# A change to a kernel

A Trainium2 kernel in raw Bass. Each change is traced through the code before it is run; then its result is given, and at the end why.

## The inputs

From the reference program:

~~~python
kernel_name = 'mk_sandwich_d1_jaxref_r8_9ef7e9'
~~~

The reference program's inputs, by name, type and shape:

~~~text
L0_attn_x: float32 [16, 512, 128]
L0_attn_w_qkv: float32 [384, 128]
L0_attn_b_qkv: float32 [384]
L0_attn_w_g1: float32 [8, 128]
L0_attn_b_g1: float32 [8]
L0_attn_w_g2: float32 [128, 8]
L0_attn_b_g2: float32 [128]
L0_attn_w_out: float32 [128, 128]
L0_attn_b_out: float32 [128]
L0_attn_ln_g: float32 [128]
L0_attn_ln_b: float32 [128]
L0_ffn_router_w: float32 [8, 128]
L0_ffn_rg: float32 [8, 128, 512]
L0_ffn_ru: float32 [8, 128, 512]
L0_ffn_rd: float32 [8, 512, 128]
L0_ffn_sg: float32 [128, 1024]
L0_ffn_su: float32 [128, 1024]
L0_ffn_sd: float32 [1024, 128]
~~~

## The kernel

This version passes the check below. Parts that the changes do not touch are left out, as marked.

~~~python
from contextlib import ExitStack
import concourse.bass as bass
from concourse import mybir
ALU = mybir.AluOpType
ACT = mybir.ActivationFunctionType
AX = mybir.AxisListType
F32 = mybir.dt.float32
F32R = mybir.dt.float32r
BF16 = mybir.dt.bfloat16
U32 = mybir.dt.uint32
ts = bass.ts
ds = bass.ds
P = 128
H = 128
LN_EPS = 1e-5
RMS_EPS = 1.1920929e-07
HEAD_DIM = 8
def build(nc, x, w_qkv_t, b_qkv, b_qkv_t, w_g1, b_g1, w_g2_t, b_g2, w_out_t, b_out, ln_g, ln_b,
          router_t, rg, ru, rd, sg, su, sd, out):
    B, N, _ = x.shape
    J = N // P
    E = rg.shape[0]
    IR = rg.shape[2]
    IS = sg.shape[1]
    CR = IR // P
    CS = IS // P
    CAP = max(int(1.25 * B * N / E), 1)
    SLOTS = E * CAP
    BLOCKS = [(a, min(N, CAP - a)) for a in range(0, CAP, N)]
    NBLK = len(BLOCKS)
    K = 2
    LAG = 3
    RING = 4
    slot_x = nc.dram_tensor("slot_x", [SLOTS, H], F32, kind="Internal").ap()
    slot_y = nc.dram_tensor("slot_y", [SLOTS + 1, H], F32, kind="Internal").ap()
    with ExitStack() as ctx:
        def sb(name, shape, dt=F32):
            return ctx.enter_context(nc.sbuf_tensor(name, shape, dt))
        def sem(name):
            return ctx.enter_context(nc.semaphore(name))
        bank = [ctx.enter_context(nc.psum_tensor(f"bank{i}", [P, 512], F32)) for i in range(8)]
        passed = sem("passed")
        def alone(eng):
            eng.sem_inc(passed, 1)
        def need(eng, s, count):
            if not isinstance(count, int) or count > 0:
                eng.wait_ge(s, count)
# ... lines 48 to 59 left out
        def expert_loads(e):
            return [(raw[:, 0:IR], rg[ds(e, 1)].rearrange("e p i -> p (e i)")),
                    (raw[:, IR:2 * IR], ru[ds(e, 1)].rearrange("e p i -> p (e i)")),
                    (raw[:, 2 * IR:3 * IR].rearrange("p (c h) -> p c h", h=H),
                     rd[ds(e, 1)].rearrange("e (c p) h -> p (e c) h", p=P))]
        rd_sum = sb("rd_sum", [P, IR // P])
        w_summed, w_centred = sem("w_summed"), sem("w_centred")
        def centre_rd(v, e):
            w = raw[:, 2 * IR:3 * IR].rearrange("p (c h) -> p c h", h=H)
            v.wait_ge(w_in, e * 48 + 48)
            v.reduce_sum(rd_sum[:, :], w, AX.X).then_inc(w_summed, 1)
            v.wait_ge(w_summed, e + 1)
            v.scalar_tensor_tensor(out=w, in0=rd_sum[:, :].rearrange("p (c o) -> p c o", o=1)
                                   .broadcast_to([P, CR, H]), scalar=-1.0 / H, in1=w,
                                   op0=ALU.mult, op1=ALU.add).then_inc(w_centred, 1)
        with ExitStack() as c1:
            def sb1(name, shape, dt=F32):
                return c1.enter_context(nc.sbuf_tensor("a_" + name, shape, dt))
# ... lines 78 to 97 left out
            ones_row = sb1("ones_row", [1, P])
            ones_r = sb1("ones_r", [1, P], F32R)
            wr = sb1("wr", [P, E])
            wr_hi = sb1("wr_hi", [P, E], F32R)
            wr_lo = sb1("wr_lo", [P, E], F32R)
            head_mask = sb1("head_mask", [P, H])
            identb = sb1("identb", [P, P], BF16)
            before = sb1("before", [P, P], BF16)
            onesb = sb1("onesb", [P, P], BF16)
            expert_id = sb1("expert_id", [P, J * E])
            expert_base = sb1("expert_base", [P, J * E])
            st = sb1("st", [P, J * 6])
            mv = sb1("mv", [P, J * 2])
            ve = sb1("ve", [P, 2 * J])
            rs = sb1("rs", [P, 2 * J])
            ve_o = sb1("ve_o", [P, J])
            rs_o = sb1("rs_o", [P, J])
            xn = sb1("xn", [P, N])
            xn_t = sb1("xn_t", [P, N])
            q_t = sb1("q_t", [P, N])
            ek_t = sb1("ek_t", [P, N])
            ek = sb1("ek", [P, N])
            tg = [sb1(f"tg{q}", [P, N]) for q in range(2)]
            kmax = sb1("kmax", [P, 1])
            kbias = sb1("kbias", [P, 1])
# ... lines 123 to 178 left out
            S = {n: sem(n) for n in names}
# ... lines 180 to 182 left out
            SCATTERS = 16 * K * J
            SHARED_1 = B // 2
            FILLS = SLOTS * H // P // 1024 + 1
# ... lines 186 to 190 left out
            def over_features(t):
                return t.rearrange("p (j o) -> p j o", o=1).broadcast_to([P, J, H])
            def steps(fori, step):
                for i in range(4):
                    step(i // 2, i, i % 2)
                with fori(2, B // 2 - 1) as h:
                    step(h, h * 2, 0)
                    step(h, h * 2 + 1, 1)
                for i in range(B - 2, B + 2):
                    step(i // 2, i, i % 2)
            def stages(i):
                if not isinstance(i, int):
                    return (True,) * 7
                return i < B, 1 <= i <= B, i >= 2, i >= 2, i + 1 < B, i + 2 < B, i >= 3
# ... lines 205 to 216 left out
                def load_x(i, q):
                    sp.dma_start(res[:, ds(i * N, N)],
                                 x[ds(i, 1)].rearrange("b (p j) h -> p (b j h)", p=P)).then_inc(x_in[q], 16)
# ... lines 220 to 227 left out
                def next_x(i, q):
                    sp.wait_ge(S["mv1"], i - 1)
                    load_x(i, q)
# ... lines 231 to 243 left out
            def _(g):
# ... lines 245 to 267 left out
                def power(dst, src, ready, done, n, width):
                    g.wait_ge(S[ready], n + 1)
                    g.tensor_tensor(dst[:, 0:width], src[:, 0:width], mhalf[:, 0:width], ALU.pow).then_inc(S[done], 1)
                def low(m, c):
                    g.wait_ge(S["hhi"], m * CS + c + 1)
                    need(g, S["down"], m * CS + c - RING + 1)
                    g.tensor_tensor(h_lo[c % RING][:, :], hid[c % 2], h_hi[c % RING][:, :].bitcast(F32),
                                    ALU.subtract).then_inc(S["hlo_odd"], 1)
                def scatter(q, cs):
                    for c in cs:
                        g.indirect_dma_start(
                            out=slot_x, out_offset=bass.IndirectOffsetOnAxis(ap=slot_now[q][:, c:c + 1], axis=0),
                            in_=tile_of(xf[q], c % J), in_offset=None,
                            bounds_check=SLOTS - 1, oob_is_err=False).then_inc(scattered[q], 16)
                def step(h, i, q):
                    attend, project, route, share, ahead, moments, routed = stages(i)
                    if isinstance(i, int) and i == 3:
                        g.wait_ge(S["filled"], 16 * FILLS)
                    if routed:
                        g.wait_ge(S["slot_now"], i - 2)
                        alone(g)
                        scatter(1 - q, range(0, 2))
                    if routed and not (isinstance(i, int) and i > B):
                        low(h - 1 - (1 - q), 4 * (1 - q) + 3)
                    if routed:
                        scatter(1 - q, range(2, 5))
                    if project:
                        power(rs3, ve3, "ve3", "rs3", i - 1, J)
                    if routed:
                        scatter(1 - q, range(5, 8))
                    if share and not (isinstance(i, int) and i >= B):
                        low(h - 1, 4 * q + 1)
                    if project:
                        power(rs4, ve4, "ve4", "rs4", i - 1, J)
                    if attend:
                        power(rs_o, ve_o, "ve_o", "rs_o", i, J)
                    power(rs, ve, "ve12", "rs12", i + 2, 2 * J)
                g.wait_ge(S["ident"], 7)
                for b in range(2):
                    power(rs, ve, "ve12", "rs12", b, 2 * J)
                steps(g.Fori, step)
                g.wait_ge(S["slot_now"], B)
                scatter((B - 1) % 2, range(K * J))
                for q in range(2):
                    g.wait_ge(scattered[q], SCATTERS * B // 2)
            @block.scalar
            def _(act):
                def copy(dst, src):
                    return nc.scalar.activation(dst, src, ACT.Copy)
                def squares_of(ready, n, ssq, done, scratch):
                    act.wait_ge(S[ready], n + 1)
                    for j in range(J):
                        o = nc.scalar.activation(tile_of(scratch, j), tile_of(oy_ps, j), ACT.Square,
                                                 accum_out=ssq[:, j:j + 1])
                    o.then_inc(S[done], 1)
                def silu(m, c):
                    act.wait_ge(S["gate"], m * CS + c + 1)
                    need(act, S["hid"], m * CS + c)
                    nc.scalar.activation(gated, gate_ps[:, :], ACT.Silu).then_inc(S["silu"], 1)
                def high(m, c):
                    act.wait_ge(S["hid"], m * CS + c + 1)
                    need(act, S["down"], m * CS + c - RING + 1)
                    copy(h_hi[c % RING][:, :], hid[c % 2]).then_inc(S["hhi"], 1)
                def shared_out(m):
                    act.wait_ge(S["down"], m * CS + CS)
                    need(act, S["yr_ps"], m)
                    copy(y_t[:, :], sy_ps[:, :]).then_inc(S["yt"], 1)
                def shared_rows(m):
                    act.wait_ge(S["yr_ps"], m + 1)
                    copy(shared[:, ds(m * N, N)], small_ps[:, :]).then_inc(S["yr"], 1)
                def weight_tanh(r):
                    act.wait_ge(S["dls"], r + 1)
                    nc.scalar.activation(tw[:, :], dls[:, :], ACT.Tanh, scale=0.5).then_inc(S["tanh_w"], 1)
                def high_shared(k):
                    copy(s_hi[:, k * IS:(k + 1) * IS], s_raw[:, k * IS:(k + 1) * IS]).then_inc(S["s_hi_done"], 1)
                def turn_xn(b):
                    act.wait_ge(S["xnT_ps"], b + 1)
                    need(act, S["g_in"], b)
                    copy(xn_t[:, :], turn_ps[:, :]).then_inc(S["xnT"], 1)
                def step(h, i, q):
                    attend, project, route, share, ahead, moments, routed = stages(i)
                    n, r, m, c = i - 1, i - 2, h - 1, 4 * q
                    later = not (isinstance(m, int) and m == 0)
                    if attend:
                        act.wait_ge(S["kbias"], i + 1)
                        nc.scalar.activation(ek_t[:, :], kg_ps[:, :], ACT.Exp, bias=kbias[:, 0:1], scale=1.0,
                                             accum_out=ksum[:, 0:1]).then_inc(S["exp"], 1)
                    if routed:
                        high(m if q == 1 else m - 1, 3 if q == 1 else CS - 1)
                    if project:
                        act.wait_ge(S["onT_ps"], n + 1)
                        nc.scalar.activation(oa, turn_ps[:, :], ACT.Identity, bias=lnb[:, 0:1],
                                             scale=lng[:, 0:1]).then_inc(S["oa"], 1)
                    if attend:
                        act.wait_ge(S["ekT_ps"], i + 1)
                        copy(ek[:, :], small_ps[:, :]).then_inc(S["ek"], 1)
                    if routed:
                        weight_tanh(r - 1)
                    if attend:
                        act.wait_ge(S["g_in"], i + 1)
                        nc.scalar.activation(tg[q][:, :], kg_ps[:, :], ACT.Tanh, bias=bg_half[:, 0:1],
                                             scale=0.5).then_inc(S["tanh_g"], 1)
                    if isinstance(i, int) and i == 0:
                        for k in range(2):
                            act.wait_ge(s_in[k], 16)
                            high_shared(k)
                    if share:
                        silu(m, c)
                    if project:
                        squares_of("y_ps", n, ssq_y, "ssq_y", ek_t)
                    if route:
                        act.wait_ge(S["lgt_ps"], r + 1)
                        copy(lgt[:, :], kg_ps[0:E, :]).then_inc(S["lgt"], 1)
# ... lines 381 to 384 left out
                    if share:
                        high(m, c)
                        silu(m, c + 1)
                    if ahead:
# ... lines 389 to 421 left out
            def _(v):
# ... lines 423 to 426 left out
                v.memset(takenb[:, :], 0.0).then_inc(S["setup_dve"], 1)
                v.memset(ve[:, :], 1.0).then_inc(S["setup_dve"], 1)
                def res_tile(b, j):
                    return res[:, ds(b * N + j * H, H)]
                def centre_sd():
                    w = s_raw[:, 2 * IS:3 * IS].rearrange("p (c h) -> p c h", h=H)
                    v.wait_ge(s_in[2], 16)
                    v.reduce_sum(sd_sum[:, :], w, AX.X).then_inc(S["sd_sums"], 1)
                    v.wait_ge(S["sd_sums"], 1)
                    v.scalar_tensor_tensor(out=w, in0=sd_sum[:, :].rearrange("p (c o) -> p c o", o=1)
                                           .broadcast_to([P, CS, H]), scalar=-1.0 / H, in1=w,
                                           op0=ALU.mult, op1=ALU.add).then_inc(S["sd_centred"], 1)
                def low_shared(k):
                    v.wait_ge(S["s_hi_done"], k + 1)
                    v.tensor_tensor(s_lo[:, k * IS:(k + 1) * IS], s_raw[:, k * IS:(k + 1) * IS],
                                    s_hi[:, k * IS:(k + 1) * IS].bitcast(F32), ALU.subtract).then_inc(S["s_lo_done"], 1)
                    v.wait_ge(S["s_lo_done"], k + 1)
                def hidden(m, c):
                    v.wait_ge(S["silu"], m * CS + c + 1)
                    v.wait_ge(S["up"], m * CS + c + 1)
                    need(v, S["hlo_odd" if c % 2 else "hlo_even"], m * (CS // 2) + c // 2)
                    v.tensor_tensor(hid[c % 2], gated, up_ps[:, :], ALU.mult).then_inc(S["hid"], 1)
                def low(m, c):
                    v.wait_ge(S["hhi"], m * CS + c + 1)
                    need(v, S["down"], m * CS + c - RING + 1)
                    v.tensor_tensor(h_lo[c % RING][:, :], hid[c % 2], h_hi[c % RING][:, :].bitcast(F32),
                                    ALU.subtract).then_inc(S["hlo_odd" if c % 2 else "hlo_even"], 1)
                def stats_of_x(b, q, loads):
                    v.wait_ge(x_in[q], loads * 16)
                    alone(v)
                    for j in range(J):
                        o = v.bn_stats(st[:, 6 * j:6 * j + 6], res_tile(b, j))
                    o.then_inc(S["stats1"], 1)
                def moments_of_x(b):
                    v.wait_ge(S["stats1"], b + 1)
                    need(v, S["xn"], b)
                    alone(v)
                    for j in range(J):
                        o = v.bn_aggr(mv[:, 2 * j:2 * j + 2], st[:, 6 * j:6 * j + 6])
                    o.then_inc(S["mv1"], 1)
                    v.wait_ge(S["mv1"], b + 1)
                    return v.tensor_scalar(ve[:, 0:J], var_of(mv), LN_EPS, None, ALU.add)
                def normalise_x(b):
                    v.wait_ge(S["rs12"], b + 1)
                    need(v, S["aT_ps"], b)
                    for j in range(J):
                        o = v.tensor_scalar(tile_of(xn, j), res_tile(b, j), mean_of(mv, j), rs[:, j:j + 1],
                                            ALU.subtract, ALU.mult)
                    o.then_inc(S["xn"], 1)
                def weights_of(r):
                    v.wait_ge(S["tanh_w"], r + 1)
                    v.tensor_scalar(wts[:, ds(r * K * J, J)], tw[:, :], 0.5, 0.5, ALU.mult, ALU.add)
                    v.tensor_scalar(wts[:, ds(r * K * J + J, J)], tw[:, :], -0.5, 0.5, ALU.mult,
                                    ALU.add).then_inc(S["wts"], 1)
                def logit_distance(r):
                    v.wait_ge(S["dl"], r + 1)
                    v.wait_ge(S["rs12"], r + 5)
                    v.tensor_tensor(dls[:, :], dl[:, :], rs[:, J:2 * J], ALU.mult).then_inc(S["dls"], 1)
                def sum_slots(r):
                    v.wait_ge(S["picked"], r + 1)
                    v.tensor_reduce(slotf[:, :], picked[:, :].rearrange("p (c e) -> p c e", e=E), AX.X,
                                    ALU.add).then_inc(S["slotf"], 1)
                def write_slots(r, q):
                    v.wait_ge(S["slotf"], r + 1)
                    v.tensor_scalar(slot_now[q][:, :], slotf[:, :], float(SLOTS), None,
                                    ALU.add).then_inc(S["slot_now"], 1)
                    v.tensor_scalar(slots[:, ds(r * K * J, K * J)], slotf[:, :], float(SLOTS), None,
                                    ALU.add).then_inc(S["slots"], 1)
                def step(h, i, q):
                    attend, project, route, share, ahead, moments, routed = stages(i)
                    n, r, m, c = i - 1, i - 2, h - 1, 4 * q
                    if attend:
                        v.wait_ge(S["k_in"], i + 1)
                        v.tensor_reduce(kmax[:, :], kg_ps[:, :], AX.X, ALU.max, negate=True).then_inc(S["kmax"], 1)
                    if attend:
                        v.wait_ge(S["kmax"], i + 1)
                        v.tensor_scalar(kbias[:, :], kmax[:, :], bqkv[:, 1:2], bqkv[:, 1:2], ALU.subtract,
                                        ALU.add).then_inc(S["kbias"], 1)
                    if routed:
                        logit_distance(r - 1)
                        low(m if q == 1 else m - 1, 2 if q == 1 else CS // 2 + 2)
                    if isinstance(i, int) and i > B:
                        low(m, 3)
                    if project:
                        v.wait_ge(S["oa"], n + 1)
                        v.wait_ge(S["tanh_g"], n + 1)
                        v.scalar_tensor_tensor(out=u, in0=tg[1 - q][:, :], scalar=1.0, in1=oa,
                                               op0=ALU.add, op1=ALU.mult).then_inc(S["u"], 1)
                    if attend:
                        v.wait_ge(S["exp"], i + 1)
                        v.reciprocal(rksum[:, :], ksum[:, :]).then_inc(S["rksum"], 1)
                    if routed:
                        weights_of(r - 1)
                    if attend:
                        v.wait_ge(S["aT_ps"], i + 1)
                        v.tensor_copy(a_t[:, :], small_ps[:, 0:H]).then_inc(S["aT"], 1)
                    if isinstance(i, int) and i == 2:
                        v.wait_ge(S["filled"], 16 * FILLS)
                    if share:
                        hidden(m, c)
                    if attend:
                        v.wait_ge(S["kv_ps"], i + 1)
                        v.scalar_tensor_tensor(out=kv[:, :], in0=small_ps[:, 0:H], scalar=rksum[:, 0:1],
                                               in1=bv_row[:, :], op0=ALU.mult, op1=ALU.add).then_inc(S["kvn"], 1)
                        v.wait_ge(S["kvn"], i + 1)
                        v.tensor_tensor_reduce(out=kvh[:, :], in0=kv[:, :], in1=head_mask[:, :], scale=1.0,
                                               scalar=0.0, op0=ALU.mult, op1=ALU.add,
                                               accum_out=kv_sum[:, 0:1]).then_inc(S["kvh"], 1)
                    if project:
                        v.wait_ge(S["ssq_y"], n + 1)
                        v.tensor_scalar(ve3[:, :], ssq_y[:, :], 1.0 / H, LN_EPS, ALU.mult,
                                        ALU.add).then_inc(S["ve3"], 1)
                    if attend:
                        v.wait_ge(S["kvh"], i + 1)
                        need(v, S["out_ps"], i)
                        v.scalar_tensor_tensor(out=kvm[:, :], in0=kv_sum[:, 0:1].broadcast_to([P, H]),
                                               scalar=-1.0 / H, in1=kvh[:, :], op0=ALU.mult,
                                               op1=ALU.add).then_inc(S["kvm"], 1)
                    if isinstance(i, int) and i < 2:
                        low_shared(0) if i == 0 else centre_sd()
                    if ahead:
                        normalise_x(i + 1)
                    if moments:
                        stats_of_x(i + 2, q, h + 2)
                    if route:
                        v.tensor_tensor(ms1[:, :], rs4[:, :], rs4[:, :], ALU.mult).then_inc(S["ms1"], 1)
                        v.wait_ge(S["ms1"], r + 1)
                        v.tensor_tensor(ms2[:, :], ms1[:, :], var_of(mv4), ALU.mult).then_inc(S["ms2"], 1)
                    if moments:
                        o = moments_of_x(i + 2)
                    if route:
                        v.wait_ge(S["ms2"], r + 1)
                        o = v.tensor_scalar(ve[:, J:2 * J], ms2[:, :], RMS_EPS, None, ALU.add)
                    o.then_inc(S["ve12"], 1)
                    if project:
                        v.wait_ge(S["rs3"], n + 1)
                        for j in range(J):
                            o = v.scalar_tensor_tensor(out=res_tile(n, j), in0=tile_of(oy_ps, j), scalar=rs3[:, j:j + 1],
                                                       in1=res_tile(n, j), op0=ALU.mult, op1=ALU.add)
                        o.then_inc(S["res"], 1)
                    if share:
                        hidden(m, c + 1)
                    if project:
                        v.wait_ge(S["res"], n + 1)
                        alone(v)
                        for j in range(J):
                            o = v.bn_stats(st4[:, 6 * j:6 * j + 6], res_tile(n, j))
                        o.then_inc(S["st4"], 1)
                    if share:
                        low(m, c)
                    if project:
                        v.wait_ge(S["st4"], n + 1)
                        alone(v)
                        for j in range(J):
                            o = v.bn_aggr(mv4[:, 2 * j:2 * j + 2], st4[:, 6 * j:6 * j + 6])
                        o.then_inc(S["mv4"], 1)
                    if route:
                        v.wait_ge(S["lg_ps"], r + 1)
                        v.tensor_copy(lg[:, :], kg_ps[:, 0:J * E]).then_inc(S["lg"], 1)
                    if project:
                        v.wait_ge(S["mv4"], n + 1)
                        v.tensor_scalar(ve4[:, :], var_of(mv4), LN_EPS, None, ALU.add).then_inc(S["ve4"], 1)
                    if share:
                        hidden(m, c + 2)
# ... lines 591 to 600 left out
                    if attend:
                        v.wait_ge(S["ssq_o"], i + 1)
                        v.tensor_scalar(ve_o[:, :], ssq_o[:, :], 1.0 / H, LN_EPS, ALU.mult,
                                        ALU.add).then_inc(S["ve_o"], 1)
                    if route:
                        v.wait_ge(S["top"], r + 1)
# ... lines 607 to 618 left out
                        v.wait_ge(S["oh"], r + 1)
                        v.tensor_tensor(mask[:, :], oh[:, 0:J * E], oh[:, J * E:], ALU.add).then_inc(S["mask"], 1)
                    if project:
                        v.wait_ge(S["rs4"], n + 1)
                        need(v, scattered[1 - q], SCATTERS * (h - 1 + q))
                        need(v, S["xfT_ps"], n - 1)
# ... lines 625 to 628 left out
                    if route:
                        v.wait_ge(S["mask"], r + 1)
                        v.tensor_reduce(newly[:, :], mask[:, :].rearrange("p (j e) -> p e j", e=E), AX.X,
                                        ALU.add).then_inc(S["newly"], 1)
                        v.wait_ge(S["rank_ps"], r + 1)
                        v.tensor_scalar(fits[:, :], kg_ps[:, 0:J * E], float(CAP), None, ALU.is_lt)
                        v.tensor_tensor(place[:, :], kg_ps[:, 0:J * E], expert_base[:, :],
                                        ALU.add).then_inc(S["place"], 1)
                        v.wait_ge(S["newly"], r + 1)
                        v.tensor_tensor(taken[:, :], taken[:, :], newly[:, :], ALU.add).then_inc(S["taken"], 1)
                        v.wait_ge(S["place"], r + 1)
                        v.tensor_tensor(placed[:, :], place[:, :], fits[:, :], ALU.mult).then_inc(S["placed"], 1)
                        v.wait_ge(S["taken"], r + 1)
                        v.tensor_copy(takenb[:, :], taken[:, :]).then_inc(S["takenb"], 1)
                        v.wait_ge(S["placed"], r + 1)
                        v.tensor_tensor(picked[:, :].rearrange("p (k c) -> p k c", k=K),
                                        placed[:, :].rearrange("p (o c) -> p o c", o=1).broadcast_to([P, K, J * E]),
                                        oh[:, :].rearrange("p (k c) -> p k c", k=K), ALU.mult).then_inc(S["picked"], 1)
                    if share:
                        hidden(m, c + 3)
                    if route:
                        sum_slots(r)
                    if attend:
                        v.wait_ge(S["rs_o"], i + 1)
                        need(v, S["onT_ps"], i)
                        v.tensor_tensor(jh(on), jh(oy_ps[:, :]), over_features(rs_o[:, :]),
                                        ALU.mult).then_inc(S["on"], 1)
                    if route:
                        write_slots(r, q)
                    if project:
                        v.wait_ge(S["xf_hi"], n + 1)
                        v.tensor_tensor(xf_lo[:, ds(n * N, N)], turn_ps[:, :], xf_hi[:, ds(n * N, N)].bitcast(F32),
                                        ALU.subtract).then_inc(S["xf_lo"], 1)
                v.wait_ge(S["ident"], 7)
                stats_of_x(0, 0, 1)
                moments_of_x(0).then_inc(S["ve12"], 1)
                normalise_x(0)
                stats_of_x(1, 1, 1)
                moments_of_x(1).then_inc(S["ve12"], 1)
                v.wait_ge(S["setup_act"], 2)
                v.tensor_tensor(wr_lo[:, :], wr[:, :], wr_hi[:, :].bitcast(F32), ALU.subtract).then_inc(S["setup_dve"], 1)
                v.reduce_sum(wo_sum[:, :], wo_half[:, :], AX.X).then_inc(S["wo_sums"], 1)
                v.reduce_sum(bo_sum[:, :], bo_row[:, :], AX.X).then_inc(S["wo_sums"], 1)
                v.wait_ge(S["wo_sums"], 2)
                v.scalar_tensor_tensor(out=wo_c[:, :], in0=wo_sum[:, 0:1].broadcast_to([P, H]), scalar=-1.0 / H,
                                       in1=wo_half[:, :], op0=ALU.mult, op1=ALU.add).then_inc(S["setup_dve"], 1)
                v.scalar_tensor_tensor(out=bo_c[:, :], in0=bo_sum[:, 0:1].broadcast_to([1, H]), scalar=-1.0 / H,
                                       in1=bo_row[:, :], op0=ALU.mult, op1=ALU.add).then_inc(S["bo_centred"], 1)
                v.wait_ge(S["bo_hi"], 2)
                v.tensor_tensor(bo_lo[:, :], bo_c[:, :], bo_hi[:, :].bitcast(F32),
                                ALU.subtract).then_inc(S["setup_dve"], 1)
                v.wait_ge(S["wg_psum"], 1)
                v.tensor_copy(wg[:, :], small_ps[:, 0:H]).then_inc(S["wg_copied"], 1)
                v.tensor_scalar(bg_half[:, :], small_ps[:, H:H + 1], bg2[:, 0:1], 0.5, ALU.add,
                                ALU.mult).then_inc(S["bg_ready"], 1)
                steps(v.Fori, step)
                logit_distance(B - 1)
# ... lines 686 to 690 left out
            def _(pe):
                mm = nc.tensor.matmul
                def transposes(dst, src):
                    for j in range(J):
                        o = nc.tensor.transpose(dst[:, j * P:(j + 1) * P], src[:, j * P:(j + 1) * P], ident[:, :])
                    return o
                def product(dst, wa, a_hi, a_lo, start, stop):
                    mm(dst, s_lo[:, wa:wa + P], a_hi, start=start, stop=False)
                    mm(dst, s_hi[:, wa:wa + P], a_lo, start=False, stop=False)
                    return mm(dst, s_hi[:, wa:wa + P], a_hi, start=False, stop=stop)
                def gate(m, c):
                    need(pe, S["silu"], m * CS + c)
                    product(gate_ps[:, :], c * P, xf_hi[:, ds(m * N, N)], xf_lo[:, ds(m * N, N)], True,
                            True).then_inc(S["gate"], 1)
                def up(m, c):
                    need(pe, S["hid"], m * CS + c)
                    product(up_ps[:, :], IS + c * P, xf_hi[:, ds(m * N, N)], xf_lo[:, ds(m * N, N)], True,
                            True).then_inc(S["up"], 1)
                def down(m, c):
                    pe.wait_ge(S["hlo_odd" if c % 2 else "hlo_even"], m * (CS // 2) + c // 2 + 1)
                    if c == 0:
                        need(pe, S["yt"], m)
                    product(sy_ps[:, :], 2 * IS + c * P, h_hi[c % RING][:, :], h_lo[c % RING][:, :],
                            c == 0, c == CS - 1).then_inc(S["down"], 1)
                def down_behind(m, c):
                    if c >= LAG:
                        down(m, c - LAG)
                    elif not (isinstance(m, int) and m == 0):
                        down(m - 1, CS + c - LAG)
                def shared_rows(m):
                    pe.wait_ge(S["yt"], m + 1)
                    transposes(small_ps, y_t).then_inc(S["yr_ps"], 1)
                def turn_xn(b):
                    pe.wait_ge(S["xn"], b + 1)
                    need(pe, S["oa"], b - 1)
                    need(pe, S["xnT"], b)
                    transposes(turn_ps, xn).then_inc(S["xnT_ps"], 1)
                def step(h, i, q):
                    attend, project, route, share, ahead, moments, routed = stages(i)
# ... lines 730 to 849 left out
        with ExitStack() as c2:
            def sb2(name, shape, dt=F32):
                return c2.enter_context(nc.sbuf_tensor(name, shape, dt))
            UPB = CR
            UPE = NBLK * CR
            W = CR * P
# ... lines 856 to 869 left out
            R = {n: sem(n) for n in names}
            x_in = [sem(f"r_x_in{q}") for q in range(2)]
            y_out = [sem(f"r_y_out{q}") for q in range(2)]
            PAIR = 2 * NBLK
            assert PAIR % 2 == 0 and NBLK * CR % RING == 0
            def size(k):
                return BLOCKS[k % NBLK][1]
            block = c2.enter_context(nc.Block())
            @block.sync
            def _(sp):
                def load_w(e):
                    for dst, src in expert_loads(e):
                        sp.dma_start(dst, src).then_inc(w_in, 16)
                def slot_rows(t, e, k):
                    a, n = BLOCKS[k % NBLK]
                    return t[ds(e * CAP + a, n)].rearrange("(p j) h -> p (j h)", p=P)
                def load_x(e, k):
                    sp.dma_start(xg[k % 2][:, 0:size(k)], slot_rows(slot_x, e, k)).then_inc(x_in[k % 2], 16)
                def store_y(m, k, cold):
                    sp.wait_ge(R["r_yr"], m * PAIR + k + 1)
                    sp.dma_start(slot_rows(slot_y, m * 2 + k // NBLK, k), y_rows[k % 2][:, 0:size(k)])\
                      .then_inc(y_out[k % 2], 16)
# ... lines 892 to 904 left out
                M = E // 2
# ... lines 906 to 915 left out
            def unit(m, c):
                return m * (2 * UPE) + c
            @block.scalar
            def _(act):
                def split_w(m, q, warm):
                    act.wait_ge(w_centred, m * 2 + q + 1)
                    if warm:
                        act.wait_ge(R["r_down"], unit(m - 1, (q + 1) * UPE))
                    nc.scalar.activation(w_hi[q][:, :], raw[:, :], ACT.Copy).then_inc(R["r_whi"], 1)
                def split_x(m, k, warm):
                    b = m * PAIR + k
                    act.wait_ge(R["r_xt_ps"], b + 1)
                    if warm or k >= 2:
                        act.wait_ge(R["r_up"], unit(m, (k - 1) * CR))
                    nc.scalar.activation(xt_hi[k % 2][:, 0:size(k)], xt_ps[:, 0:size(k)],
                                         ACT.Copy).then_inc(R["r_xt_hi"], 1)
                def silu(m, c, warm):
                    act.wait_ge(R["r_gate"], unit(m, c) + 1)
                    if warm or c >= 1:
                        act.wait_ge(R["r_hid"], unit(m, c))
                    n = size(c // CR)
                    nc.scalar.activation(gated[:, 0:n], gate_ps[c % 2][:, 0:n], ACT.Silu).then_inc(R["r_silu"], 1)
                def high(m, c, warm):
                    act.wait_ge(R["r_hid"], unit(m, c) + 1)
                    if warm or c >= RING:
                        act.wait_ge(R["r_down"], unit(m, c) - RING + 1)
                    n = size(c % (2 * UPE) // CR)
                    nc.scalar.activation(h_hi[c % RING][:, 0:n], hid[c % 2][:, 0:n], ACT.Copy).then_inc(R["r_hhi"], 1)
                def y_copy(m, k, warm):
                    b = m * PAIR + k
                    act.wait_ge(R["r_down"], b * CR + CR)
                    if warm or k >= 1:
                        act.wait_ge(R["r_yr_ps"], b)
                    n = size(k)
                    nc.scalar.activation(y_t[:, 0:n], y_ps[k % 2][:, 0:n], ACT.Copy).then_inc(R["r_yt"], 1)
# ... lines 951 to 975 left out
                M = E // 2
# ... lines 977 to 986 left out
                def low(m, c, warm):
                    g.wait_ge(R["r_hhi"], unit(m, c) + 1)
                    if warm or c >= RING:
                        g.wait_ge(R["r_down"], unit(m, c) - RING + 1)
                    n = size(c // CR)
                    g.tensor_tensor(h_lo[c % RING][:, 0:n], hid[c % 2][:, 0:n],
                                    h_hi[c % RING][:, 0:n].bitcast(F32), ALU.subtract).then_inc(R["r_hlo"], 1)
# ... lines 994 to 999 left out
            def _(v):
                def split_w(m, q, warm):
                    v.wait_ge(R["r_whi"], m * 2 + q + 1)
                    v.tensor_tensor(w_lo[q][:, :], raw[:, :], w_hi[q][:, :].bitcast(F32),
                                    ALU.subtract).then_inc(R["r_wlo"], 1)
                def split_x(m, k):
                    b = m * PAIR + k
                    v.wait_ge(R["r_xt_hi"], b + 1)
                    v.tensor_tensor(xt_lo[k % 2][:, 0:size(k)], xt_ps[:, 0:size(k)],
                                    xt_hi[k % 2][:, 0:size(k)].bitcast(F32), ALU.subtract).then_inc(R["r_xt_lo"], 1)
                def hidden(m, c, warm):
                    v.wait_ge(R["r_silu"], unit(m, c) + 1)
                    v.wait_ge(R["r_up"], unit(m, c) + 1)
                    if warm or c >= 2:
                        v.wait_ge(R["r_hlo"], unit(m, c) - 1)
                    n = size(c // CR)
                    v.tensor_tensor(hid[c % 2][:, 0:n], gated[:, 0:n], up_ps[c % 2][:, 0:n],
                                    ALU.mult).then_inc(R["r_hid"], 1)
                def y_copy(m, k, warm):
                    b = m * PAIR + k
                    v.wait_ge(R["r_yr_ps"], b + 1)
                    if warm or k >= 2:
                        v.wait_ge(y_out[k % 2], (m * (PAIR // 2) + k // 2) * 16)
                    n = size(k)
                    v.tensor_copy(y_rows[k % 2][:, 0:n], yr_ps[:, 0:n]).then_inc(R["r_yr"], 1)
# ... lines 1025 to 1044 left out
                M = E // 2
# ... lines 1046 to 1054 left out
            def _(pe):
                mm = nc.tensor.matmul
                def x_in_t(m, k, warm):
                    n = size(k)
                    half = m * (PAIR // 2) + k // 2
                    pe.wait_ge(x_in[k % 2], half * 16 + 16)
                    if warm or k >= 1:
                        pe.wait_ge(R["r_xt_lo"], m * PAIR + k)
                    for j in range(n // P):
                        o = nc.tensor.transpose(xt_ps[:, j * P:(j + 1) * P], xg[k % 2][:, j * P:(j + 1) * P],
                                                ident[:, :])
                    o.then_inc(R["r_xt_ps"], 1)
                def product(dst, q, wa, a_hi, a_lo, start, stop):
                    mm(dst, w_lo[q][:, wa:wa + P], a_hi, start=start, stop=False)
                    mm(dst, w_hi[q][:, wa:wa + P], a_lo, start=False, stop=False)
                    return mm(dst, w_hi[q][:, wa:wa + P], a_hi, start=False, stop=stop)
# ... lines 1071 to 1085 left out
                def down(m, c, warm):
                    k, q = c // CR, c // UPE
                    n = size(k)
                    pe.wait_ge(R["r_hlo"], unit(m, c) + 1)
                    if c % CR == 0 and (warm or k >= 2):
                        pe.wait_ge(R["r_yt"], m * PAIR + k - 1)
                    product(y_ps[k % 2][:, 0:n], q, 2 * W + (c % CR) * P, h_hi[c % RING][:, 0:n],
                            h_lo[c % RING][:, 0:n], c % CR == 0, c % CR == CR - 1).then_inc(R["r_down"], 1)
                def y_in_rows(m, k, warm):
                    b = m * PAIR + k
                    pe.wait_ge(R["r_yt"], b + 1)
                    if warm or k >= 1:
                        pe.wait_ge(R["r_yr"], b)
                    for j in range(size(k) // P):
                        o = nc.tensor.transpose(yr_ps[:, j * P:(j + 1) * P], y_t[:, j * P:(j + 1) * P],
                                                ident[:, :])
                    o.then_inc(R["r_yr_ps"], 1)
                def pair(m, first, last):
                    U = 2 * UPE
# ... lines 1105 to 1121 left out
                M = E // 2
# ... lines 1123 to 1131 left out
        with ExitStack() as c3:
            def sb3(name, shape, dt=F32):
                return c3.enter_context(nc.sbuf_tensor(name, shape, dt))
            HB = B // 2
# ... lines 1136 to 1140 left out
            KEPT, FRESH = 0, 1
# ... lines 1142 to 1152 left out
            Q = {n: sem(n) for n in names}
# ... lines 1154 to 1156 left out
            GATHERS = 16 * K * J
# ... lines 1158 to 1161 left out
            def _(sp):
                with sp.Fori(0, HB) as g:
                    for w in range(2):
                        sp.wait_ge(fin_done[w], g + 1)
                        sp.dma_start(out[ds(batch[w](g), 1)].rearrange("b (p j) h -> p (b j h)", p=P), fin[w][:, :])\
                          .then_inc(stored[w], 16)
                for w in range(2):
                    sp.wait_ge(stored[w], 16 * HB)
            @block.scalar
            def _(act):
                def copy(dst, src):
                    return nc.scalar.activation(dst, src, ACT.Copy)
                def silu(g, c):
                    act.wait_ge(Q["t_gate"], g * CS + c + 1)
                    need(act, Q["t_hid"], g * CS + c - 1)
                    nc.scalar.activation(gated[c % 2][:, :], gate_ps[c % 2][:, :], ACT.Silu).then_inc(Q["t_silu"], 1)
                def high(g, c):
                    act.wait_ge(Q["t_hid"], g * CS + c + 1)
                    need(act, Q["t_down"], g * CS + c - RING + 1)
                    copy(h_hi[c % RING][:, :], hid[c % 2][:, :]).then_inc(Q["t_hhi"], 1)
                def y_copy(g):
                    act.wait_ge(Q["t_down"], g * CS + CS)
                    need(act, Q["t_yr_ps"], g)
                    copy(y_t[:, :], y_ps[:, :]).then_inc(Q["t_yt"], 1)
                def squares_of(w, g):
                    act.wait_ge(z_done[w], g + 1)
                    for j in range(J):
                        o = nc.scalar.activation(tile_of(squares, j), tile_of(z[w], j), ACT.Square,
                                                 accum_out=ssq[w][:, j:j + 1])
                    o.then_inc(ssq_done[w], 1)
# ... lines 1192 to 1213 left out
            def _(gp):
                def gather(w, g, cs):
                    for c in cs:
                        gp.indirect_dma_start(out=tile_of(routed[w][c // J], c % J), out_offset=None, in_=slot_y,
                                              in_offset=bass.IndirectOffsetOnAxis(ap=idx[w][:, c:c + 1], axis=0),
                                              bounds_check=SLOTS, oob_is_err=False).then_inc(gathered[w], 16)
                def powers(n):
                    gp.wait_ge(Q["t_ve"], n)
                    gp.tensor_tensor(rs[:, :], ve[:, :], mhalf[:, 0:2 * J], ALU.pow).then_inc(Q["t_rs"], 1)
                def step(g, first):
                    for w in range(2):
                        gp.wait_ge(idx_set[w], g + 1)
                        if not first:
                            gp.wait_ge(z_done[w], g)
                        alone(gp)
                        gather(w, g, range(0, 2))
                        if w == KEPT and not first:
                            powers(g)
                        gather(w, g, range(2, K * J))
# ... lines 1233 to 1238 left out
            def _(v):
                def index(w, g):
                    need(v, gathered[w], g * GATHERS)
                    v.tensor_copy(idx[w][:, :], slots[:, ds(batch[w](g) * K * J, K * J)]).then_inc(idx_set[w], 1)
                def hidden(g, c):
                    v.wait_ge(Q["t_silu"], g * CS + c + 1)
                    v.wait_ge(Q["t_up"], g * CS + c + 1)
                    need(v, Q["t_hlo"], g * CS + c - 1)
                    v.tensor_tensor(hid[c % 2][:, :], gated[c % 2][:, :], up_ps[c % 2][:, :],
                                    ALU.mult).then_inc(Q["t_hid"], 1)
                def low(g, c):
                    v.wait_ge(Q["t_hhi"], g * CS + c + 1)
                    need(v, Q["t_down"], g * CS + c - RING + 1)
                    v.tensor_tensor(h_lo[c % RING][:, :], hid[c % 2][:, :], h_hi[c % RING][:, :].bitcast(F32),
                                    ALU.subtract).then_inc(Q["t_hlo"], 1)
                def mix_first(w, g):
                    v.wait_ge(gathered[w], g * GATHERS + GATHERS)
                    if w == FRESH:
                        v.wait_ge(Q["t_yr_ps"], g + 1)
                    need(v, fin_done[w], g)
                    for j in range(J):
                        part = tile_of(yr_ps, j) if w == FRESH else shared[:, ds(g * N + j * H, H)]
                        o = v.scalar_tensor_tensor(out=tile_of(z[w], j), in0=tile_of(routed[w][0], j),
                                                   scalar=wts[:, ds(batch[w](g) * K * J + j, 1)], in1=part,
                                                   op0=ALU.mult, op1=ALU.add)
                    o.then_inc(z_first[w], 1)
                def mix_second(w, g):
                    v.wait_ge(z_first[w], g + 1)
                    alone(v)
                    for j in range(J):
                        o = v.scalar_tensor_tensor(out=tile_of(z[w], j), in0=tile_of(routed[w][1], j),
                                                   scalar=wts[:, ds(batch[w](g) * K * J + J + j, 1)],
                                                   in1=tile_of(z[w], j), op0=ALU.mult, op1=ALU.add)
                    o.then_inc(z_done[w], 1)
                def variance(w, g):
                    v.wait_ge(ssq_done[w], g + 1)
                    return v.tensor_scalar(ve[:, w * J:(w + 1) * J], ssq[w][:, :], 1.0 / H, LN_EPS, ALU.mult, ALU.add)
                def final(w, g, powers):
                    v.wait_ge(Q["t_rs"], powers)
                    need(v, stored[w], g * 16)
                    alone(v)
                    for j in range(J):
                        o = v.scalar_tensor_tensor(out=tile_of(fin[w], j), in0=tile_of(z[w], j),
                                                   scalar=rs[:, w * J + j:w * J + j + 1],
                                                   in1=res[:, ds(batch[w](g) * N + j * H, H)],
                                                   op0=ALU.mult, op1=ALU.add)
                    o.then_inc(fin_done[w], 1)
# ... lines 1286 to 1314 left out
                index(KEPT, 0)
                v.memset(ve[:, :], 1.0).then_inc(Q["t_ones"], 1)
                step(0, True, False, False)
                step(1, False, True, False)
# ... lines 1319 to 1333 left out
                def product(dst, wa, a_hi, a_lo, start, stop):
                    mm(dst, s_lo[:, wa:wa + P], a_hi, start=start, stop=False)
                    mm(dst, s_hi[:, wa:wa + P], a_lo, start=False, stop=False)
                    return mm(dst, s_hi[:, wa:wa + P], a_hi, start=False, stop=stop)
                def gate_up(g, c):
                    b = batch[FRESH](g)
                    need(pe, Q["t_silu"], g * CS + c - 1)
                    a = (xf_hi[:, ds(b * N, N)], xf_lo[:, ds(b * N, N)])
                    product(gate_ps[c % 2][:, :], c * P, *a, True, True).then_inc(Q["t_gate"], 1)
                    need(pe, Q["t_hid"], g * CS + c - 1)
                    product(up_ps[c % 2][:, :], IS + c * P, *a, True, True).then_inc(Q["t_up"], 1)
                def down(g, c):
                    pe.wait_ge(Q["t_hlo"], g * CS + c + 1)
                    if c == 0:
                        need(pe, Q["t_yt"], g)
                    product(y_ps[:, :], 2 * IS + c * P, h_hi[c % RING][:, :], h_lo[c % RING][:, :],
                            c == 0, c == CS - 1).then_inc(Q["t_down"], 1)
                def y_in_rows(g):
                    pe.wait_ge(Q["t_yt"], g + 1)
                    need(pe, z_first[FRESH], g)
                    for j in range(J):
                        o = nc.tensor.transpose(yr_ps[:, j * P:(j + 1) * P], y_t[:, j * P:(j + 1) * P], ident[:, :])
                    o.then_inc(Q["t_yr_ps"], 1)
                def step(g, first):
                    for c in range(CS):
                        gate_up(g, c)
                        if c >= LAG:
                            down(g, c - LAG)
                        elif not first:
                            down(g - 1, CS + c - LAG)
                        if c == LAG and not first:
                            y_in_rows(g - 1)
# ... lines 1366 to 1372 left out
def kernel(**inputs):
# ... lines 1374 to 1399 left out
    args = [nc.dram_tensor(n, v.shape, F32, kind="ExternalInput").ap() for n, v in arrays.items()]
    out = nc.dram_tensor("out", arrays["x"].shape, F32, kind="ExternalOutput").ap()
# ... lines 1402 to 1405 left out
~~~

## The check

Each version is built for the chip and then run in the instruction-level simulator with its race detector on. The run must end, and the outputs must be finite and agree with the reference within bounds. A version can fail by a data race, a semaphore race, a deadlock, NaN or inf, wrong values, a read of memory that it has not written, or a refusal by the build. The simulator fills memory that was never written with NaN and refuses most reads of bytes that still belong to an earlier tile. The race detector takes semaphore waits and drains, with what follows from them, as order. Queue order serves between TensorE's matmuls and transposes, except in the row-tile case below; on another engine it does not order a compute instruction's write after an earlier compute instruction's read, whatever the distance. It also counts as data races, when nothing orders them, two engines on one PSUM bank and 32-partition quadrant, reads included; two matmuls from different row tiles of one tiling mode into one bank and quadrant; and two Pool instructions in which different Q7 cores both read or both write the same 16 partitions, the cores being counted from each operand's start partition. A wait on an engine's compute instruction covers its earlier compute instructions. Most reads of SBUF or PSUM bytes last written under another tensor's name are refused, padding included.

## Change 1, to the kernel above

~~~diff
--- before.py
+++ after.py
@@ -107,7 +107,7 @@
             expert_id = sb1("expert_id", [P, J * E])
             expert_base = sb1("expert_base", [P, J * E])
             st = sb1("st", [P, J * 6])
-            mv = sb1("mv", [P, J * 2])
+            mv = [sb1(f"mv{q}", [P, J * 2]) for q in range(2)]
             ve = sb1("ve", [P, 2 * J])
             rs = sb1("rs", [P, 2 * J])
             ve_o = sb1("ve_o", [P, J])
@@ -301,6 +301,8 @@
                         power(rs4, ve4, "ve4", "rs4", i - 1, J)
                     if attend:
                         power(rs_o, ve_o, "ve_o", "rs_o", i, J)
+                    if ahead:
+                        g.wait_ge(S["xn"], i + 2)
                     power(rs, ve, "ve12", "rs12", i + 2, 2 * J)
                 g.wait_ge(S["ident"], 7)
                 for b in range(2):
@@ -352,8 +354,6 @@
                         act.wait_ge(S["kbias"], i + 1)
                         nc.scalar.activation(ek_t[:, :], kg_ps[:, :], ACT.Exp, bias=kbias[:, 0:1], scale=1.0,
                                              accum_out=ksum[:, 0:1]).then_inc(S["exp"], 1)
-                    if routed:
-                        high(m if q == 1 else m - 1, 3 if q == 1 else CS - 1)
                     if project:
                         act.wait_ge(S["onT_ps"], n + 1)
                         nc.scalar.activation(oa, turn_ps[:, :], ACT.Identity, bias=lnb[:, 0:1],
@@ -361,6 +361,8 @@
                     if attend:
                         act.wait_ge(S["ekT_ps"], i + 1)
                         copy(ek[:, :], small_ps[:, :]).then_inc(S["ek"], 1)
+                    if routed:
+                        high(m if q == 1 else m - 1, 3 if q == 1 else CS - 1)
                     if routed:
                         weight_tanh(r - 1)
                     if attend:
@@ -457,20 +459,19 @@
                     for j in range(J):
                         o = v.bn_stats(st[:, 6 * j:6 * j + 6], res_tile(b, j))
                     o.then_inc(S["stats1"], 1)
-                def moments_of_x(b):
+                def moments_of_x(b, q):
                     v.wait_ge(S["stats1"], b + 1)
-                    need(v, S["xn"], b)
                     alone(v)
                     for j in range(J):
-                        o = v.bn_aggr(mv[:, 2 * j:2 * j + 2], st[:, 6 * j:6 * j + 6])
+                        o = v.bn_aggr(mv[q][:, 2 * j:2 * j + 2], st[:, 6 * j:6 * j + 6])
                     o.then_inc(S["mv1"], 1)
                     v.wait_ge(S["mv1"], b + 1)
-                    return v.tensor_scalar(ve[:, 0:J], var_of(mv), LN_EPS, None, ALU.add)
-                def normalise_x(b):
+                    return v.tensor_scalar(ve[:, 0:J], var_of(mv[q]), LN_EPS, None, ALU.add)
+                def normalise_x(b, q):
                     v.wait_ge(S["rs12"], b + 1)
                     need(v, S["aT_ps"], b)
                     for j in range(J):
-                        o = v.tensor_scalar(tile_of(xn, j), res_tile(b, j), mean_of(mv, j), rs[:, j:j + 1],
+                        o = v.tensor_scalar(tile_of(xn, j), res_tile(b, j), mean_of(mv[q], j), rs[:, j:j + 1],
                                             ALU.subtract, ALU.mult)
                     o.then_inc(S["xn"], 1)
                 def weights_of(r):
@@ -507,11 +508,23 @@
                         low(m if q == 1 else m - 1, 2 if q == 1 else CS // 2 + 2)
                     if isinstance(i, int) and i > B:
                         low(m, 3)
+                    if moments:
+                        stats_of_x(i + 2, q, h + 2)
+                    if route:
+                        v.tensor_tensor(ms1[:, :], rs4[:, :], rs4[:, :], ALU.mult).then_inc(S["ms1"], 1)
+                        v.wait_ge(S["ms1"], r + 1)
+                        v.tensor_tensor(ms2[:, :], ms1[:, :], var_of(mv4), ALU.mult).then_inc(S["ms2"], 1)
                     if project:
                         v.wait_ge(S["oa"], n + 1)
                         v.wait_ge(S["tanh_g"], n + 1)
                         v.scalar_tensor_tensor(out=u, in0=tg[1 - q][:, :], scalar=1.0, in1=oa,
                                                op0=ALU.add, op1=ALU.mult).then_inc(S["u"], 1)
+                    if moments:
+                        o = moments_of_x(i + 2, q)
+                    if route:
+                        v.wait_ge(S["ms2"], r + 1)
+                        o = v.tensor_scalar(ve[:, J:2 * J], ms2[:, :], RMS_EPS, None, ALU.add)
+                    o.then_inc(S["ve12"], 1)
                     if attend:
                         v.wait_ge(S["exp"], i + 1)
                         v.reciprocal(rksum[:, :], ksum[:, :]).then_inc(S["rksum"], 1)
@@ -545,19 +558,7 @@
                     if isinstance(i, int) and i < 2:
                         low_shared(0) if i == 0 else centre_sd()
                     if ahead:
-                        normalise_x(i + 1)
-                    if moments:
-                        stats_of_x(i + 2, q, h + 2)
-                    if route:
-                        v.tensor_tensor(ms1[:, :], rs4[:, :], rs4[:, :], ALU.mult).then_inc(S["ms1"], 1)
-                        v.wait_ge(S["ms1"], r + 1)
-                        v.tensor_tensor(ms2[:, :], ms1[:, :], var_of(mv4), ALU.mult).then_inc(S["ms2"], 1)
-                    if moments:
-                        o = moments_of_x(i + 2)
-                    if route:
-                        v.wait_ge(S["ms2"], r + 1)
-                        o = v.tensor_scalar(ve[:, J:2 * J], ms2[:, :], RMS_EPS, None, ALU.add)
-                    o.then_inc(S["ve12"], 1)
+                        normalise_x(i + 1, 1 - q)
                     if project:
                         v.wait_ge(S["rs3"], n + 1)
                         for j in range(J):
@@ -661,10 +662,10 @@
                                         ALU.subtract).then_inc(S["xf_lo"], 1)
                 v.wait_ge(S["ident"], 7)
                 stats_of_x(0, 0, 1)
-                moments_of_x(0).then_inc(S["ve12"], 1)
-                normalise_x(0)
+                moments_of_x(0, 0).then_inc(S["ve12"], 1)
+                normalise_x(0, 0)
                 stats_of_x(1, 1, 1)
-                moments_of_x(1).then_inc(S["ve12"], 1)
+                moments_of_x(1, 1).then_inc(S["ve12"], 1)
                 v.wait_ge(S["setup_act"], 2)
                 v.tensor_tensor(wr_lo[:, :], wr[:, :], wr_hi[:, :].bitcast(F32), ALU.subtract).then_inc(S["setup_dve"], 1)
                 v.reduce_sum(wo_sum[:, :], wo_half[:, :], AX.X).then_inc(S["wo_sums"], 1)
~~~

### Trace

1. The diff in order:
   - `mv` becomes two tiles `mv0`/`mv1`.
   - Pool gains `wait_ge(S["xn"], i + 2)` before the `ve12`/`rs12` power when `ahead`.
   - ACT's `high` for chunk 3 or 7 moves behind the `ek` copy.
   - `moments_of_x` takes q and loses `need(v, S["xn"], b)`; `normalise_x` takes q.
   - On Vector, `stats_of_x(i + 2)`, ms1, ms2, the two `ve` writes and the `ve12` increment move from behind `normalise_x(i + 1)` to the step's front, around `u`.
   - `normalise_x(i + 1, 1 - q)` stays at the old place.
   - The prologue calls use q = 0 and 1.

2. `mv` pairing. Step i writes `mv[q]` for batch i+2, whose parity is q, and normalises batch i+1 from `mv[1 - q]`. The prologue fills `mv[0]` for batch 0 and `mv[1]` for batch 1. Step 0 reads `mv[1]` and step 1 reads `mv[0]`, which step 0 wrote with batch 2. These match. `var_of(mv[q])` and `mean_of(mv[q], j)` receive a tile, as before. The growth is 2*J fp32 per partition, which is small.

3. Is the write to `mv[q]` ordered after its old reader, now that the `xn` wait is gone? The reader of `mv[q]` is `normalise_x(i)`, issued in step i-1 (or the prologue). In step i Vector issues kmax later than that read and then runs `v.wait_ge(S["kmax"], i + 1)`. A wait on an engine's compute instruction covers its earlier compute instructions, and `moments` implies `attend`. This closes at the kmax wait.

4. `st`: `stats_of_x(i + 2)` overwrites what `bn_aggr` of batch i+1 read. Vector already ran `wait_ge(S["mv1"], b + 1)` inside the earlier `moments_of_x`. Closed. `stats1` and `mv1` keep their one increment per batch in batch order.

5. `rs`: power n = i+2 overwrites what `normalise_x(i + 1)` reads. Formerly `ve12` = i+3 came behind that read; now it comes ahead of it. The new Pool wait asks for `xn` >= i+2. `normalise_x(0)` gives 1 and `normalise_x(i + 1)` gives i+2, so the count fits: step 0 waits for 2. Where `ahead` is false, no new normalise exists; the last one, for batch B-1, is in step B-2, where `ahead` is true. The other reader, `logit_distance(r - 1)`, precedes the `ve12` increment in the same Vector step, so Pool's `ve12` wait covers it.

6. `ve`: the opposite direction. Pool power n reads `ve[:, 0:2 * J]` in full and increments `rs12` to n+1. Step i of Vector writes `ve[:, 0:J]`, and from i = 2 also `ve[:, J:2 * J]`. The last reader is power n = i+1, so Vector needs to have seen `rs12` >= i+2 first. In the old order `normalise_x(i + 1)` ran `v.wait_ge(S["rs12"], b + 1)` with b = i+1, exactly i+2, just ahead of the writes. What supplies it now?

7. Middle trip, i = 10. `routed` is true and `logit_distance(7)` runs `v.wait_ge(S["rs12"], r + 5)` = 12 = i+2 ahead of the moved block. The write is ordered after power 11. The same holds for every i >= 3, including the last steps up to B+1, where `routed` stays true. Closed for those.

8. First trip, i = 0. `stages(0)` gives routed False (`i >= 3`), so there is no `logit_distance`. Vector's prologue waited `rs12` >= 1 in `normalise_x(0)`, then `moments_of_x(1, 1)` wrote `ve` and raised `ve12` to 2. Pool's `power(..., 1, 2 * J)` waits `ve12` >= 2 and reads `ve`. Vector goes on through the setup, waits `k_in` 1 and `kmax` 1, then `x_in[0]` 32, `stats1` 3, `mv1` 3, and writes `ve[:, 0:J]`. No `rs12` >= 2 wait stands between. The first one is now in `normalise_x(1, 1)`, later in step 0.

9. Can another semaphore carry power 1's completion to Vector by then? Pool's queue after power 1 is `steps`; at i = 0 its first instruction is the `rs_o` power, which needs `ve_o` 1, raised later in Vector's step 0. `ident` 7 is waited by Pool ahead of both powers. `k_in` 1 rests on `xn` 1, which needs only `rs12` 1. `wo_sums` is Vector's own. `x_in[0]` 32 rests on `next_x`, whose printed wait is on `mv1`, a Vector count. The printed lines show no path. The PE step, parts of ACT and of SP are left out; no printed line makes them consume `rs12`.

10. i = 1: Vector writes `ve` for batch 3 while power n = 2, issued at the end of Pool step 0, may be reading. Vector has seen `rs12` 2 in step 0, and `rs_o` 1, which precedes power 2 on Pool. The `rs3` wait that would cover power 2 comes later in step 1, as does `normalise_x(2)`'s `rs12` >= 3. Open again. i = 2: power n = 3 comes after Pool's rs3, rs4 and rs_o powers of step 1; Vector's latest of these is `rs_o` 2, ahead of power 3. `routed` is still False. Open a third time, now for both halves of `ve`.

11. Does engine locality help? Reader and writer are Pool and Vector, separate queues; the Trainium skill's overview says engines are unsynchronized except through semaphores. Typical timing likely lets power 1 finish long before, but elapsed time is not an order for the detector.

12. ms1 and ms2 in step i read `rs4` and `mv4` of batch r = i-2. `rs4` was waited as `rs4` >= n+1 in step i-1, and the next rs4 power needs a later `ve4`. `mv4` is rewritten later in step i, after the ms2 wait. Every step has `moments` or `route`, so `o` is defined before its `ve12` increment (the steps without `moments` start at B-2, where `route` holds).

13. ACT `high` behind `ekT_ps`: Pool's low of chunk 3 or 7 and its `rs3` power come later. A cycle would need PE to do the matching `down` before the ek transposes; the PE step is left out, so this is not settled. Vector reaches `exp` and `u` without that chunk. `hid[1]` is protected by `hlo_odd` in `hidden`. The Pool wait on `xn` needs only the earlier power and `aT_ps`, so it adds no visible cycle.

14. Weighing: the `mv` split and the `rs` guard hold. The `ve` write in Vector step 0 is unordered against Pool's power 1 read, with steps 1 and 2 alike. It occurs at the very start, in the printed code, on every schedule as a missing order. The forecast is a data race on `ve`; the left-out PE order is a lesser risk of a hang.

Verdict before the run: it fails with a data race (chance of passing: 6 in 100).

### Result

The version failed with a data race.

~~~text
RaceCondition: Single-core race (core 0)
WRITE(a_ve) without proper synchronization with prior op READ(a_ve) which is Pool instruction #19, but this WRITE is only synchronized with Pool instructions through #18.
Prior Instruction I-149 :  PL TensorTensor wait:S[ve12]>=2 out=[dt.float32@a_rs_set:[[8, 128], [1, 8]]] in=[dt.float32@a_ve_set:[[8, 128], [1, 8]], dt.float32@mhalf_set:[[12, 128], [1, 8]]] op=AluOpType.pow  update:S[rs12]++1
Current Instruction I-1105 : DVE TensorScalarPtr wait:S[mv1]>=3 out=[dt.float32@a_ve_set:[[8, 128], [1, 4]]] in=[dt.float32@a_mv0_set+1:[[8, 128], [2, 4]], 0.00001] op0=AluOpType.add reverse0=False op1=AluOpType.bypass reverse1=False apply_transpose=False is_tensor_scalar_addr=False is_scalar_tensor_tensor=False is_tensor_tensor_scan=False negate_second_output=False  update:S[ve12]++1
~~~

## Trying a fix

Steps 6 and 8 found it: Vector I-1105 writes a_ve from mv0 with mv1 >= 3, batch 2, while Pool instruction #19, I-149, is power 1 at ve12 >= 2. Vector is ordered only through Pool #18. Step 10 adds two more cases; a wait on rs12 >= b before the write covers all.

~~~diff
--- before.py
+++ after.py
@@ -467,4 +467,5 @@
                     o.then_inc(S["mv1"], 1)
                     v.wait_ge(S["mv1"], b + 1)
+                    need(v, S["rs12"], b)
                     return v.tensor_scalar(ve[:, 0:J], var_of(mv[q]), LN_EPS, None, ALU.add)
                 def normalise_x(b, q):
~~~

Power b - 1 raises rs12 to b, so the write for batch b follows the last read of ve, in steps 0, 1 and 2 too; in step 2 the write of the upper half follows the same wait. That power needs only events of earlier Vector steps, and from step 3 on logit_distance already waits for the same count, so no cycle is visible. The moved ACT copy and the left-out PE and SP order remain the main risk. Chance of passing: 87 in 100.

The patched version passed the check.

The run confirms that `rs12` >= b orders the `ve` writes; the patched version was not run on a chip. It cures the fault and keeps the change, giving up only, in steps 0 to 2, the overlap of Pool's power with these writes and with the Vector work queued behind them. "needs only events of earlier Vector steps" is false: power 1 also stands behind Pool's `g.wait_ge(S["ident"], 7)`, and from Pool step 2 `low` waits for ACT's `hhi`.

## Why change 1 failed

The deciding rule comes from the check: a write must be ordered after another engine's read by semaphore waits or drains, with what follows from them. The Trainium skill's overview calls unsynced concurrent access a real hazard. Before the change, `normalise_x(i + 1)` stood ahead of the `ve` writes, and its `v.wait_ge(S["rs12"], b + 1)` protected them. On a chip, a late Pool read could take batch 2's variance for batch 1. Whether timing ever allows it: not run.

The trace in hindsight. The forecast of a data race was right, and steps 6 and 8 decided it.

Step 13 has a false statement: the Pool wait on `xn` "needs only the earlier power and `aT_ps`". Those are the direct waits of `normalise_x`. Vector's in-order queue puts it behind `exp`, `kv_ps`, `ssq_y` and, with `share`, `silu` and `up`.

Steps 9 and 13 rested partly on left-out PE and ACT lines. The message settles step 9: no hidden path covered power 1's read. The patched version keeps the moved `high` and the `xn` wait and passed, so the check found no deadlock with them. Step 10's gaps in steps 1 and 2 follow from the code but were not reported; the repair closes them with counts 3 and 4.

To carry over. When a write is moved ahead of other code on the same engine, check whether a semaphore wait in that code also ordered the write after another engine's earlier read of the buffer. Count the first few trips separately, since a wait that replaces it may exist only from a later trip, as `logit_distance` does from i = 3.
